# A change to a kernel

A Trainium2 kernel in raw Bass. Each change is traced through the code before it is run; then its result is given, and at the end why.

## The inputs

The reference program's inputs, by name, type and shape:

~~~text
x: float32 [4, 1024, 1024]
ctx_1024: float32 [4, 1024, 512]
L0_attn_w_qkv: float32 [1024, 3072]
L0_attn_w_out: float32 [1024, 1024]
L0_xattn_Wq: float32 [128, 512]
L0_xattn_bq: float32 [128]
L0_xattn_Wk: float32 [128, 512]
L0_xattn_bk: float32 [128]
L0_ffn_select_weight: float32 [8, 1024, 8]
L0_ffn_select_mean_diff: float32 [8, 1024]
L0_ffn_imp_center: float32 [8]
L0_ffn_imp_slope: float32 [8]
L0_ffn_lora_update: float32 [8, 1024, 8]
L0_ffn_lora_degen: float32 [8, 1024, 8]
L0_ffn_bias_w: float32 [8, 1024]
L0_ffn_debias_w: float32 [8, 1024]
~~~

## The kernel

This version passes the check below. Parts that the changes do not touch are left out, as marked.

~~~python
from contextlib import ExitStack
import concourse.bass as bass
from concourse import mybir
F32 = mybir.dt.float32
F32R = mybir.dt.float32r
BF16 = mybir.dt.bfloat16
F16 = mybir.dt.float16
I32 = mybir.dt.int32
ALU = mybir.AluOpType
ACT = mybir.ActivationFunctionType
AX_X = mybir.AxisListType.X
P = 128
BATCH, SEQ, DM = 4, 1024, 1024
HEADS, HD = 16, 64
PAIRS = HEADS // 2
TB = SEQ // P
KC = DM // P
CTX, CD = 512, 128
CC = CTX // P
CQ = SEQ // 4
EXPERTS, SEL, LOW = 8, 8, 8
FW = EXPERTS * SEL + EXPERTS * LOW + EXPERTS
GK = EXPERTS * LOW + EXPERTS
HALF = 512
EPS = 1e-5
PARTS = 4
UP_X, UP_A = 2.0 ** 10, 2.0 ** 14
Q_OUT = 2.0 ** -19
O_OUT = 2.0 ** -14
MASKED = -2.0 ** 110
LEAST = 2.0 ** -40
PE_BODY = """
    S2 P000+ P001+ P002+ S3 P003+ P010+ M1- S4 P011+ P012+ P013+ P100+ S5 P101+ P102+ P103+ P110+ M0 S6
    P111+ P112+ P113+ S7 P200+ P201+ P202+ P203+ P210+ P211+ P212+ S0+ S1+ P213+
"""
DVE_BODY = """
    X0 L70- L71- CL21 R0 X1 L00 L01 X2 R1 WL2+ L10 R2 X3 CL00+ L11 R3 OL1- X4 L20 L21 L30 L31 R4 CL01+
    X5 L40 L41 R5 WL0++ CL10+ L50 X6 OL0 L51 R6 CL11+ L60 L61 X7 WL1++ R7 CL20+
"""
ACT_BODY = """
    E00 E01 CH21 E10 E11 E20 E21 CH00+ E30 E31 OH1- E40 E41 CH01+ E50 E51 CH10+ OH0 E60 E61 CH11+ E70 E71
    CH20+
"""
POOL_BODY = """
    WH2+ H00 H01 H10 H11 H20 H21 H30 H31 H40 H41 WH0++ H50 H51 H60 H61 WH1++ H70 H71
"""
SP_BODY = """
    T0 T1 WI1++ T2 T3 WI2++ T4 T5 WI0+++ T6 T7 V+
"""
PE_TAIL = """
    S2 S3 SC4 M1- S4 G0 S5 G1 M0 S6 G2 S7 G3 N0 N1 N2 M1 N3 B00 B01 B10 B11 B20 B21 B30 B31 N4 B40 B41 N5 B50 N6
    B51 N7 B60 B61 B70 B71 Z00 Z01 Z10 Z11 Z20 F0 Z21 Z30 D0 Z31 U0 F1 Z40 Z41 D1 F2 Z50 U1 Z51 D2 F3 Z60 U2
    D3 F4 Z61 U3 D4 Z70 U4 F5 Z71 D5 F6 P000+ P001+ P002+ P003+ U5 P010+ P011+ P012+ P013+ D6 P100+ P101+
    P102+ P103+ U6 F7 P110+ P111+ P112+ P113+ P200+ P201+ D7 P202+ P203+ P210+ U7 P211+ P212+ P213+ S0+ S1+
"""
DVE_TAIL = """
    X0 L70- L71- CL21 R0 X1 L00 L01 X2 R1 L10 R2 X3 SC4 L11 VL0 VL1 R3 KL JL0 OL1- L20 L21 X4 VL2 QL0 JL1 L30
    L31 VL3 R4 L40 L41 VL4 QL1 JL2 X5 VL5 R5 X6 OL0 L50 L51 VL6 QL2 JL3 R6 X7 VL7 QL3 L60 L61 CX0 R7
    CR0 L70 L71 CX1 CLO0 CR1 CX2 CLO1 CR2 OL1 CX3 CR3 CLO2 CLO3 RA0 LB0 LL0 RA1 LB1 LL1 RA2 LB2 RA3 LB3
    WL0+ CX4 CR4 CLO4 RA4 LB4 WL1+ CX5 CR5 CLO5 CX6 CR6 CLO6 RA5 WL2+ CX7 LB5 CR7 CLO7 RA6 LB6 AB0+ AB1+ AL0+ RA7 LB7 AL1+
    AB2+ XB0 TB0 LL2 AL2+ AB3+ TL0 LL3 XB1 TB1 AL3+ AB4+ GA0 GB0 TL1 LL4 XB2 TB2 AL4+ AB5+ WLO0 GA1 TL2 GB1
    LL5 XB3 TB3 Y0 AL5+ AB6+ WLO1 GA2 TL3 GB2 LL6 XB4 TB4 Y1 AL6+ AB7+ WLO2 GA3 TL4 GB3 LL7 XB5 TB5 Y2 AL7+
    WLO3 GA4 TL5 GB4 XB6 Y3 TB6 WLO4 GA5 TL6 GB5 Y4 XB7 WLO5 TB7 GA6 GB6 Y5 TL7 CL00+ CL01+ WLO6 GA7 CL10+
    GB7 Y6 CL11+ WL0++ CL20+ WLO7 Y7 CL21+ WL1++
"""
ACT_TAIL = """
    E00 E01 CH21 E10 E11 E20 E21 KH JH0 E30 E31 OH1- QH0 JH1 E40 E41 QH1 JH2 E50 E51 OH0 E60 E61 QH2 JH3 E70
    E71 QH3 CE0 CE1 CE2 OH1 CE3 LX0 LX1 LX2 CE4 CE5 CE6 CE7 AX0+ AX1+ AX2+ TX0 LX3 AX3+ TX1
    LX4 AX4+ GE0 TX2 WHI0 LX5 AX5+ GE1 TX3 WHI1 LX6 AX6+ GE2 TX4 WHI2 LX7 AX7+ GE3 TX5 WHI3 GE4 TX6 WHI4
    GE5 WHI5 TX7 GE6 CH00+ CH01+ WHI6 CH10+ GE7 CH11+ CH20+ WHI7 CH21+
"""
POOL_TAIL = """
    H00 H01 H10 H11 H20 H21 VH0 VH1 H30 H31 VH2 VH3 H40 H41 VH4 VH5 H50 H51 VH6 VH7 H60 H61 H70 H71 CHI0 CHI1 CHI2 CHI3 LS0 LH0 LS1 LH1 LS2 LS3 WH0+ CHI4 LS4 WH1+ CHI5 CHI6 WH2+ LS5 CHI7 LS6 AS0+ AS1+ AH0+ LS7
    AH1+ AS2+ LH2 AH2+ TS0 AS3+ TH0 LH3 AH3+ TS1 AS4+ TH1 LH4 AH4+ TS2 AS5+ TH2 LH5 AH5+ TS3 AS6+ TH3 LH6
    AH6+ TS4 AS7+ TH4 LH7 AH7+ TS5 TH5 TS6 TH6 TS7 TH7 WH0++ WH1++
"""
SP_TAIL = """
    VI0 VI1 T0 KI JI0 T1 T2 JI1 VI2 T3 VI3 JI2 VI4 T4 VI5 JI3 VI6 T5 VI7
    T6 T7 RI0 RI1 WI0+ WI1+     CT0 CT1 CT2 CT3 LT0 LT1 RI2 RI3 RI4 WI2+ CT4 RI5 CT5 CT6 RI6 CT7 RI7 AI0+ AI1+ AI2+ AT0+ AT1+ AI3+ LT2 AT2+
    TT0 AI4+ LT3 AT3+ TT1 AI5+ LT4 AT4+ AI6+ TT2 LT5 YO0 AT5+ AI7+ TT3 LT6 YO1 AT6+ TT4 LT7 YO2 AT7+ TT5
    YO3 TT6 YO4 TT7 WI0++ YO5 WI1++ YO6 WI2++ YO7 V+ WI0+++
"""
PE_START = """
    CS SC0 SC1 P000+ P001+ P002+ P003+ P010+ P011+ P012+ P013+ SC2 P100+ P101+ P102+ P103+ P110+ P111+ P112+ P113+
    SC3 P200+ P201+ P202+ P203+ P210+ P211+ P212+ P213+ S0+ S1+
"""
DVE_START = """
    AB0+ AB1+ CS SR00 SR01 AL0+ AB2+ SR02 AL1+ AB3+ SR03 AL2+ AB4+ SR04 AL3+ AB5+ SR05 AL4+ AB6+ SR06 AL5+ AB7+
    SR07 AL6+ AL7+ SC1 WL0+ SR10 SR11 SR12 CL00+ SR13 SR14 SR15 CL01+ SR16 SR17 SC2 WL1+ SR20 SR21 SR22 CL10+
    SR23 SR24 SR25 CL11+ SR26 SR27 SC3 WL2+ WL0++ CL20+ CL21+ WL1++
"""
ACT_START = """
    AX0+ AX1+ AX2+ AX3+ AX4+ AX5+ AX6+ AX7+ CH00+ CH01+ CH10+ CH11+ CH20+ CH21+
"""
POOL_START = """
    AS0+ AS1+ AH0+ AH1+ AS2+ AH2+ AS3+ AH3+ AS4+ AH4+ AS5+ AH5+ AS6+ AH6+ AS7+ AH7+ WH0+ WH1+ WH2+ WH0++ WH1++
"""
SP_START = """
    AI0+ AI1+ CS SI00 SI01 SI02 AI2+ AT0+ SI03 AI3+ AT1+ SI04 AI4+ AT2+ SI05 AI5+ AT3+ SI06 AI6+ AT4+ SI07 AI7+ AT5+
    WI0+ SI10 SI11 AT6+ AT7+ SI12 SI13 SI14 SI15 SI16 SI17 WI1+ SI20 SI21 SI22 SI23 SI24 SI25 SI26 SI27 WI2+
    WI0++ WI1++ V+ WI2++ WI0+++
"""
def steps(text):
    order = []
    for word in text.split():
        name = word.rstrip("+-")
        kind = name.rstrip("0123456789")
        order.append((kind, tuple(int(c) for c in name[len(kind):]), word.count("+") - word.count("-")))
    return order
def decoder_layer(nc, x, w_qkv, w_out, ctx_t, w_ctx, b_ctx, w_ffn, v_ffn, w_up, center, slope, out):
    es = ExitStack()
    with es:
        def sem(name):
            return es.enter_context(nc.semaphore(name))
        def sems(names):
            return [sem(n) for n in names.split()]
        def sb(stack, name, shape, dt=F32):
            return stack.enter_context(nc.sbuf_tensor(name, shape, dt))
        ident = sb(es, "ident", [P, P])
        ident_bf = sb(es, "ident_bf", [P, P], BF16)
        mask_bf = sb(es, "mask_bf", [P, P], BF16)
        ffn16 = sb(es, "ffn16", [P, 2, KC, FW], F16)
        up_hi = sb(es, "up_hi", [GK, DM], F32R)
        up_lo = sb(es, "up_lo", [GK, DM], F32R)
        ffn_c = sb(es, "ffn_c", [P, FW])
        center_b = sb(es, "center_b", [P, EXPERTS])
        slope_b = sb(es, "slope_b", [P, EXPERTS])
        rank = sb(es, "rank", [P, EXPERTS])
        neg_half = sb(es, "neg_half", [P, 1])
        bias_c = sb(es, "bias_c", [P, 2])
        tile_max = sb(es, "tile_max", [P, 40])
        part_max = sb(es, "part_max", [P, 8])
        whole_max = sb(es, "whole_max", [P, 8])
        least_max = sb(es, "least_max", [P, 8])
        power = sb(es, "power", [P, 8])
        inverse = sb(es, "inverse", [P, 8])
        up_w = sb(es, "up_w", [P, 8])
        back = sb(es, "back", [P, 4])
        sc, c_out, c_ffn, c_ffn2 = (back[:, i:i + 1] for i in range(4))
        bn1, bn2, bn3 = (sb(es, f"bn{s}", [P, 2, 2, 6]) for s in (1, 2, 3))
        mv1, mv2, mv3 = (sb(es, f"mv{s}", [P, TB, 2]) for s in (1, 2, 3))
        ve1, ve2, ve3 = (sb(es, f"ve{s}", [P, TB]) for s in (1, 2, 3))
        rs1, rs2, rs3 = (sb(es, f"rs{s}", [P, TB]) for s in (1, 2, 3))
        sh1, sh2, sh3 = (sb(es, f"sh{s}", [P, TB]) for s in (1, 2, 3))
        peak, low, den, den_s, rden = (sb(es, n, [P, 2, 2 * TB]) for n in ("peak", "low", "den", "den_s", "rden"))
        c_peak, c_low, c_den, c_den_s, c_rden = (
# ... lines 147 to 182 left out
        t2 = pn[:, 1, :].rearrange("p (s h k t) -> p s h k t", s=2, h=2, k=KC)
        w_raw = sb(es, "w_raw", [P, 2, KC * P])
        with ExitStack() as s2:
            wc_raw = sb(s2, "wc_raw", [P, 2, CC, CD])
# ... lines 187 to 201 left out
        ps_s = es.enter_context(nc.psum_tensor("ps_s", [P, 2, DM], F32))
        ps_p = es.enter_context(nc.psum_tensor("ps_p", [P, 2, HALF], F32))
        ps_o = es.enter_context(nc.psum_tensor("ps_o", [P, 2, HALF], F32))
# ... lines 205 to 208 left out
        scan_ok, sc_part, sc_turn, sc_step, sc_ok = sems(
            "scan_ok sc_part sc_turn sc_step sc_ok")
        w_in = [sem(f"w_in{s}") for s in range(2)]
        wo_in = [sem(f"wo_in{s}") for s in range(2)]
        wh_ok, w_ok, woh_ok, wo_ok = sems("wh_ok w_ok woh_ok wo_ok")
        part_ok, ch_ok, c_ok, v_in = sems("part_ok ch_ok c_ok v_in")
        s_ok, peak_ok, low_ok, e_ok, den_ok, r_ok, h_ok, l_ok = sems(
# ... lines 216 to 237 left out
        OF_PAIR = set("WI WH WL P CH CL V S X E H L T R M OH OL".split())
        def walk(engine, attend, rest):
            for kind, args, off in starts[engine]:
                if kind in OF_PAIR:
                    attend(kind, args, off - 1)
                else:
                    rest(kind, args, 0)
            for n in range(BATCH * PAIRS):
                b, p = divmod(n, PAIRS)
                for kind, args, off in (tails if p == PAIRS - 1 else bodies)[engine]:
                    if kind in OF_PAIR:
                        m = n + off
                        if p == 0 and off == 0 and kind in ("CH", "CL"):
                            continue
                        if m // PAIRS == b or p == PAIRS - 1 and 0 <= m < BATCH * PAIRS:
                            attend(kind, args, m)
                    elif b + off < BATCH:
                        rest(kind, args, b + off)
                    if n < PAIRS // 2 and (kind, args) in (("T", (1,)), ("R", (3,))):
                        for i in (2 * n, 2 * n + 1):
                            if engine == "SP":
                                rest("SI", (3, i), 0)
                            elif engine == "DVE":
                                rest("SR", (3, i), 0)
        def rows(j):
            return slice(HD * j, HD * j + HD)
        def half(h):
            return slice(h * HALF, (h + 1) * HALF)
        def block_of(t):
            return slice(t * P, (t + 1) * P)
        def scores(q):
            base = HALF * (q % 2) if q < PARTS else 0
            return slice(base, base + (q + 1) * P)
        def proj_bank(n, h):
            return ps_s[:, 0, half(h)] if n % PAIRS == 0 else ps_p[:, h, :]
        def qk_part(n, t, s, cols):
            return qk16[n % 2][:, (2 * t + s) * SEQ + cols.start:(2 * t + s) * SEQ + cols.stop]
        def pn_part(q, j, s, width):
            at0 = (2 * j + s) * width
            return pn[:, q % 2, at0:at0 + width]
        def probs_part(q, j, width):
            return probs[q % 2][:, j * SEQ:j * SEQ + width]
        def room(q):
            g, i = divmod(q, PARTS)
            return (28 * i, 28) if g else (76 + 12 * i, 12)
        def turned(q):
            at0 = room(q)[0] * P
            return pt[:, at0:at0 + 4 * (q + 1) * P].rearrange("p (a q) -> p a q", q=P)
        def keys_of(g, j, s, kb):
            q, a = max(kb, PARTS * g), 2 * j + s
            at0, step = room(q)
            return bass.AP(pt.tensor, pt.offset + (at0 + a * (q + 1) + kb) * P,
                           [pt.ap[0], [(step + a) * P, PARTS * g + PARTS - q], [1, P]])
        def heads_out(g, s, p):
            return o16[:, PARTS * g:PARTS * g + PARTS, s, p, :]
        def heads_bank(g):
            return ps_o[:, g, :].rearrange("p (t q) -> p t q", q=P)
        with nc.Block() as block:
            @block.sync
            def _(sp):
                def attend(kind, a, n):
                    if kind == "WI":
                        t, = a
                        k = 3 * n + t
                        if k >= 2:
                            sp.wait_ge(w_ok, k - 1)
                        if n % PAIRS == 0 and n > 0 and t < 2:
                            sp.wait_ge(wo_ok, n)
                        sp.dma_start(w_raw[:, k % 2, :], w_qkv[3 * (n % PAIRS) + t].rearrange("p u c d -> p (u c d)")
                                     ).then_inc(w_in[k % 2], 16)
                    elif kind == "T":
                        q, = a
                        sp.wait_ge(l_ok, 2 * (TB * n + q) + 2)
                        if q >= PARTS + 2:
                            sp.wait_ge(m_ok, 2 * n + 1)
                        elif q < PARTS and n > 0:
                            sp.wait_ge(m_ok, 2 * n)
                            if n % PAIRS == 0:
                                sp.wait_ge(xm_ok, n)
                        sp.dma_start_transpose(turned(q), pn[:, q % 2, 0:4 * (q + 1) * P]).then_inc(t_in[q % 2], 16)
                    elif kind == "V":
                        sp.wait_ge(c_ok, 6 * n + 6)
                        if n >= 2:
                            sp.wait_ge(m_ok, 2 * n - 2)
                        sp.dma_start_transpose(vn[:, n % 2, :, :, :].rearrange("p s k d -> p (s k) d"),
                                               vt16[:, :, :].rearrange("p s d -> p (s d)")).then_inc(v_in, 16)
                def constants():
                    sp.dma_start(ffn_raw[:, :, :], w_ffn.rearrange("(k p) c -> p k c", p=P)).then_inc(set_in, 16)
                    sp.dma_start(vec_raw[:, :, :], v_ffn.rearrange("(k p) c -> p k c", p=P)).then_inc(set_in, 16)
                    sp.dma_start(up_raw[:, :], w_up).then_inc(set_in, 16)
                    sp.dma_start(center_b[:, :], center.broadcast_to([P, EXPERTS])).then_inc(set_in, 16)
                    sp.dma_start(slope_b[:, :], slope.broadcast_to([P, EXPERTS])).then_inc(set_in, 16)
                    sp.dma_start(bias_c[:, :], b_ctx).then_inc(set_in, 16)
                def rest(kind, a, b):
                    if kind == "SI":
                        j, i = a
                        if j < 3:
                            s = 8 * j + i
                            if s >= 16:
                                sp.wait_ge(scan_ok, s - 15)
                            sp.dma_start(scan[s // 8 % 2][:, s % 8, :], w_qkv[3 * i + j].rearrange("p u c d -> p (u c d)")
                                         ).then_inc(scan_in[s % 16], 16)
                        else:
                            if i >= 2:
                                sp.wait_ge(scan_ok, 24 + i - 1)
                            sp.dma_start(wo_scan[:, i % 2, :], w_out[i]).then_inc(wo_scan_in[i % 2], 16)
                        return
                    if kind == "CS":
                        constants()
                        return
                    i, = a if a else (0,)
                    T = TB * b + i
                    if kind == "AI":
                        if T >= 2:
                            sp.wait_ge(a_lo, T - 1)
                        if b > 0 and i < 2:
                            sp.wait_ge(n_lo, TB * b)
                        sp.dma_start(x_in[:, T % 2, :], x[b, i]).then_inc(a_in[T % 2], 16)
                    elif kind == "AT":
                        sp.wait_ge(a_lo, T + 1)
                        if b > 0:
                            sp.wait_ge(out_mm, TB * b)
                        sp.dma_start_transpose(xt[:, :, :, :].rearrange("p s k q -> p (s k) q")[:, :, block_of(i)],
                                               xh1[:, T % 2, :, :].rearrange("p s d -> p (s d)")
                                               ).then_inc(xt_in[T % 2], 16)
                    elif kind == "VI":
                        if i < 2:
                            sp.wait_ge(w_ok, 3 * PAIRS * (b + 1))
                        else:
                            sp.wait_ge(wo_ok, T - 1)
                        sp.dma_start(w_raw[:, i % 2, :], w_out[i]).then_inc(wo_in[i % 2], 16)
                    elif kind == "KI":
                        sp.wait_ge(part_ok, 6 * PAIRS * (b + 1))
                        sp.dma_start(wc_raw[:, :, :, :], w_ctx).then_inc(k_in, 16)
                    elif kind == "JI":
                        if i > 0:
                            sp.wait_ge(j_ok, 4 * b + i)
                        else:
                            sp.wait_ge(v_in, 16 * PAIRS * (b + 1))
                        sp.dma_start(ctx_raw[:, :, :], ctx_t[b, :, :, i * CQ:(i + 1) * CQ]).then_inc(j_in, 16)
                    elif kind == "RI":
                        if i >= 2:
                            sp.wait_ge(x1_ok, T - 1)
                        else:
                            sp.wait_ge(l_ok, 2 * TB * PAIRS * (b + 1))
                        sp.dma_start(x_res[:, i % 2, :], x[b, i]).then_inc(xr_in[i % 2], 16)
                    elif kind == "CT":
                        sp.wait_ge(n_lo, T + 1)
                        sp.wait_ge(m_ok, 2 * PAIRS * (b + 1))
                        sp.dma_start_transpose(at[:, :, :, :].rearrange("p s k q -> p (s k) q")[:, :, block_of(i)],
                                               cn[:, i % 2, :, :].rearrange("p s d -> p (s d)")
                                               ).then_inc(at_in[i % 2], 16)
                    elif kind == "LT":
                        sp.wait_ge(b_lo, T + 1)
                        if i >= 2:
                            sp.wait_ge(xm_ok, T - 1)
                        sp.dma_start_transpose(t2[:, i % 2, :, :, :].rearrange("p s k t -> p (s k) t"),
                                               xh2.rearrange("p s d -> p (s d)")).then_inc(t2_in, 16)
                    elif kind == "TT":
                        sp.wait_ge(d_lo, T + 1)
                        if i >= 2:
                            sp.wait_ge(f_mm, T - 1)
                        sp.dma_start_transpose(t3[:, i % 2, :, :, :].rearrange("p s k t -> p (s k) t"),
                                               xh3.rearrange("p s d -> p (s d)")).then_inc(t3_in, 16)
                    elif kind == "YO":
                        sp.wait_ge(y_ok, T + 1)
                        sp.dma_start(out[b, i], x1[:, i, :]).then_inc(y_out, 16)
                walk("SP", attend, rest)
                sp.wait_ge(set_in, 96)
                sp.wait_ge(y_out, 16 * TB * BATCH)
            @block.tensor
            def _(pe):
                def three(ps, lhs, rhs, ks, start=True, stop=True):
                    for k in ks:
                        (lh, ll), (rh, rl) = lhs(k), rhs(k)
                        pe.matmul(ps, lh, rh, start=start and k == ks[0], stop=False)
                        pe.matmul(ps, lh, rl, start=False, stop=False)
                        mm = pe.matmul(ps, ll, rh, start=False, stop=stop and k == ks[-1])
                    return mm
                def attend(kind, a, n):
                    b, p = divmod(n, PAIRS)
                    if kind == "P":
                        t, h, part = a
                        m = 6 * n + 2 * t + h
                        if part == 0:
                            if m >= 2:
                                pe.wait_ge(c_ok, m - 1)
                            if h == 0:
                                pe.wait_ge(w_ok, 3 * n + t + 1)
                            if p == 0 and t == 0:
                                for s in range(2):
                                    pe.wait_ge(xt_in[s], 16 * (4 * b + 2 * h + 2))
                                if b > 0:
                                    pe.wait_ge(x2_ok, TB * b)
                            if p == 1 and t == 0 and b > 0:
                                pe.wait_ge(y_ok, TB * b)
                        mm = three(proj_bank(n, h), lambda c: (w16[:, t, 0, c, :], w16[:, t, 1, c, :]),
# ... lines 435 to 438 left out
                    elif kind == "S":
                        q, = a
                        if q == 0:
                            pe.wait_ge(c_ok, 6 * n + (6 if p == 0 else 4))
                        if q >= PARTS:
                            pe.wait_ge(e_ok, 2 * (TB * n + q))
# ... lines 445 to 461 left out
                    elif kind == "M":
# ... lines 463 to 466 left out
                        if n > 0:
                            pe.wait_ge(o_ok, 2 * n + g - 1)
                        if p == 0 and b > 0:
                            pe.wait_ge(f_g if g == 0 else ll_ok, TB * b)
                        for kb in range(PARTS * g + PARTS):
                            c = max(kb - PARTS * g, 0) * P
                            for vs, s in ((0, 0), (0, 1), (1, 0)):
                                for j in range(2):
                                    mm = pe.matmul(ps_o[rows(j), g, c:HALF], vn[:, n % 2, vs, kb, rows(j)],
                                                   keys_of(g, j, s, kb), start=kb == 0 and vs == 0 and s == 0,
                                                   stop=kb == PARTS * g + PARTS - 1 and vs == 1)
                        mm.then_inc(m_ok, 1)
                def constants():
                    pe.wait_ge(set_prod, 1)
                    pe.wait_ge(set_cst, 1)
                    for k in range(KC):
                        mm = pe.matmul(ps_p[:, 0, 0:FW], ones[:, :], ffn_prod[:, k, :], start=k == 0, stop=k == KC - 1)
                    mm.then_inc(set_mm, 1)
                def rest(kind, a, b):
                    if kind == "SC":
# ... lines 487 to 489 left out
                        if j == 4:
                            pe.wait_ge(c_ok, 6 * PAIRS)
                        pe.wait_ge(sc_part, j + 1)
                        if j == 0:
# ... lines 494 to 497 left out
                    if kind == "CS":
                        constants()
                        return
                    i, h = a if len(a) == 2 else (a[0], 0)
                    T = TB * b + i
                    if kind == "G":
                        pe.wait_ge(j_ok, 4 * b + i + 1)
                        if i == 0:
                            pe.wait_ge(kl_ok, b + 1)
                            pe.wait_ge(c_ok, 6 * PAIRS * (b + 1))
                        else:
                            pe.wait_ge(ql_ok, 8 * b + 2 * i)
                        for t in range(2):
                            three(ps_p[:, t, 0:CQ], lambda c: (wc_hi[:, t, c, :], wc_lo[:, t, c, :]),
                                  lambda c: (ctx_hi[:, c, :], ctx_lo[:, c, :]), list(range(CC))).then_inc(g_mm, 1)
                    elif kind == "N":
                        if i == 0:
                            pe.wait_ge(ql_ok, 8 * b + 8)
                        else:
                            pe.wait_ge(ce_ok, T)
                        for t in range(2):
# ... lines 519 to 521 left out
                    elif kind == "B":
                        if h == 0:
                            if i == 0:
                                pe.wait_ge(o_ok, 2 * PAIRS * (b + 1))
                                pe.wait_ge(wo_ok, KC * (b + 1))
                            if i < 2:
                                pe.wait_ge(e_ok, 2 * TB * PAIRS * (b + 1))
                            else:
                                pe.wait_ge(x1_ok, T - 1)
                        mm = three(ps_s[:, i % 2, half(h)], lambda c: (o16[:, i, 0, c, :], o16[:, i, 1, c, :]),
# ... lines 532 to 534 left out
                    elif kind == "Z":
                        if h == 0:
# ... lines 537 to 540 left out
                            if i < 2:
                                pe.wait_ge(x1_ok, TB * b + 7 + i)
                            else:
                                pe.wait_ge(x2_ok, T - 1)
                        mm = three(ps_s[:, i % 2, half(h)], lambda c: (t2[:, i % 2, 0, c, :], t2[:, i % 2, 1, c, :]),
# ... lines 546 to 559 left out
                    elif kind == "U":
                        pe.wait_ge(ll_ok, T + 1)
                        if i == 0:
                            pe.wait_ge(ce_ok, TB * (b + 1))
                        else:
                            pe.wait_ge(y_ok, T)
                        for t in range(2):
                            mm = three(ps_p[:, t, :], lambda c: (lt_hi[:, :], lt_lo[:, :]),
                                       lambda c: (up_hi[:, half(t)], up_lo[:, half(t)]), [0])
                        mm.then_inc(u_mm, 1)
                walk("PE", attend, rest)
            @block.scalar
            def _(act):
                def attend(kind, a, n):
                    b, p = divmod(n, PAIRS)
                    if kind == "CH":
                        t, h = a
                        m = 6 * n + 2 * t + h
                        act.wait_ge(part_ok, m + 1)
                        if t < 2:
                            if n >= 2:
                                act.wait_ge(s_ok, TB * (n - 1))
                            if p == 1:
                                act.wait_ge(a_lo, TB * (b + 1))
                            to = qk_part(n, t, 0, half(h))
                        else:
                            if n > 0:
                                act.wait_ge(v_in, 16 * n)
                            to = vt16[:, 0, half(h)]
                        act.activation(to, proj_bank(n, h), ACT.Copy, scale=Q_OUT).then_inc(ch_ok, 1)
                    elif kind == "E":
                        q, j = a
                        Q, w = TB * n + q, (q + 1) * P
                        act.wait_ge(low_ok, Q + 1)
                        if Q >= 2:
                            act.wait_ge(l_ok, 2 * Q - 3 + j)
                        if p == 0 and q < 2:
                            for s in range(2):
                                act.wait_ge(xt_in[s], 16 * 4 * (b + 1))
                            if b > 0:
                                act.wait_ge(y_ok, TB * b)
                        i = 2 * q + j
                        act.activation(probs_part(q, j, w), ps_s[:, j, scores(q)], ACT.Exp, bias=low[:, n % 2, i:i + 1],
                                       scale=sc, accum_out=den[:, n % 2, i:i + 1]).then_inc(e_ok, 1)
                    elif kind == "OH":
                        g, = a
                        act.wait_ge(m_ok, 2 * n + g + 1)
                        if p == 0 and b > 0:
                            act.wait_ge(y_out, 16 * TB * b)
                        if n == 0:
                            act.wait_ge(scan_ok, 24)
                        act.activation(heads_out(g, 0, p), heads_bank(g), ACT.Copy, scale=O_OUT).then_inc(oh_ok, 1)
                def rest(kind, a, b):
                    i, = a if a else (0,)
                    T = TB * b + i
                    if kind == "AX":
                        act.wait_ge(a_sh, T + 1)
                        act.activation(x_in[:, T % 2, :], x_in[:, T % 2, :], ACT.Identity, bias=sh1[:, i:i + 1],
                                       scale=rs1[:, i:i + 1]).then_inc(a_xn, 1)
                    elif kind == "KH":
                        act.wait_ge(k_in, 16 * (b + 1))
                        act.activation(wc_hi[:, :, :, :], wc_raw[:, :, :, :], ACT.Copy).then_inc(kh_ok, 1)
                    elif kind == "JH":
                        act.wait_ge(j_in, 16 * (4 * b + i + 1))
                        if i > 0:
                            act.wait_ge(g_mm, 8 * b + 2 * i)
                        else:
                            act.wait_ge(s_ok, TB * (PAIRS * (b + 1) - 1))
                        act.activation(ctx_hi[:, :, :], ctx_raw[:, :, :], ACT.Copy).then_inc(jh_ok, 1)
                    elif kind == "QH":
                        for t in range(2):
                            act.wait_ge(g_mm, 8 * b + 2 * i + t + 1)
                            act.activation(qk_hi[:, t, i * CQ:(i + 1) * CQ], ps_p[:, t, 0:CQ], ACT.Identity,
                                           bias=bias_c[:, t:t + 1], scale=1.0).then_inc(qh_ok, 1)
                    elif kind == "CE":
                        act.wait_ge(n_low, T + 1)
                        if i < 2:
                            act.wait_ge(s_ok, TB * PAIRS * (b + 1))
                        else:
                            act.wait_ge(n_lo, T - 1)
                        act.activation(c_probs[:, i % 2, :], ps_p[:, :, :].rearrange("p h d -> p (h d)"), ACT.Exp,
                                       bias=c_low[:, i:i + 1], scale=1.0, accum_out=c_den[:, i:i + 1]).then_inc(ce_ok, 1)
                    elif kind == "LX":
                        act.wait_ge(b_sh, T + 1)
                        if i > 0:
                            act.wait_ge(b_lo, T)
                        else:
                            for s in range(2):
                                act.wait_ge(t_in[s], 16 * 4 * PAIRS * (b + 1))
                        act.activation(xn2, x1[:, i, :], ACT.Identity, bias=sh2[:, i:i + 1],
                                       scale=rs2[:, i:i + 1]).then_inc(b_xn, 1)
                    elif kind == "TX":
                        act.wait_ge(d_sh, T + 1)
                        if i >= 2:
                            act.wait_ge(f_x, T - 1)
                        else:
                            act.wait_ge(n_mm, TB * (b + 1))
                        act.activation(xn3[:, i % 2, :], x1[:, i, :], ACT.Identity, bias=sh3[:, i:i + 1],
                                       scale=rs3[:, i:i + 1]).then_inc(d_xn, 1)
                    elif kind == "GE":
                        act.wait_ge(f_z, T + 1)
                        act.activation(g8[:, 5, :], g8[:, 4, :], ACT.Exp, scale=-1.0).then_inc(f_e, 1)
                    elif kind == "WHI":
                        act.wait_ge(l_turn, T + 1)
                        if T > 0:
                            act.wait_ge(u_mm, T)
                        act.activation(lt_hi[:, :], ps_o[0:GK, 1, 0:P], ACT.Copy).then_inc(lt_ok, 1)
                walk("ACT", attend, rest)
            @block.vector
            def _(dve):
                def pair_rest(to, bank, scale, rounded, ok):
                    dve.scalar_tensor_tensor(out=to, in0=bank, scalar=scale, in1=rounded, op0=ALU.mult,
                                             op1=ALU.subtract).then_inc(ok, 1)
                def stats(src, bn, mv, T, ok_bn, ok_mv):
                    for h in range(2):
                        ins = dve.bn_stats(bn[:, T % 2, h, :], src[:, half(h)])
                    ins.then_inc(ok_bn, 1)
                    dve.wait_ge(ok_bn, T + 1)
                    dve.bn_aggr(mv, bn[:, T % 2, :, :].rearrange("p h c -> p (h c)")).then_inc(ok_mv, 1)
                def attend(kind, a, n):
                    b, p = divmod(n, PAIRS)
                    if kind == "WL":
                        t, = a
                        k = 3 * n + t
                        dve.wait_ge(wh_ok, k + 1)
                        pair_rest(w16[:, t, 1, :, :].rearrange("p c d -> p (c d)"), w_raw[:, k % 2, :],
                                  up_w[:, t + 1:t + 2], w16[:, t, 0, :, :].rearrange("p c d -> p (c d)"), w_ok)
                    elif kind == "CL":
                        t, h = a
                        dve.wait_ge(ch_ok, 6 * n + 2 * t + h + 1)
                        if t < 2:
                            hi, lo = (qk_part(n, t, s, half(h)) for s in range(2))
                        else:
                            hi, lo = (vt16[:, s, half(h)] for s in range(2))
                        pair_rest(lo, proj_bank(n, h), Q_OUT, hi, c_ok)
                    elif kind == "X":
                        q, = a
                        Q, r = TB * n + q, slice(2 * q, 2 * q + 2)
                        dve.wait_ge(s_ok, Q + 1)
                        if q < PARTS:
                            dve.tensor_reduce(peak[:, n % 2, 2 * q:2 * q + 1], ps_s[:, 0, scores(q)], AX_X, ALU.max)
                            dve.tensor_reduce(peak[:, n % 2, 2 * q + 1:2 * q + 2], ps_s[:, 1, scores(q)], AX_X,
                                              ALU.max).then_inc(peak_ok, 1)
                        else:
                            dve.tensor_reduce(peak[:, n % 2, r], ps_s[:, :, scores(q)], AX_X,
                                              ALU.max).then_inc(peak_ok, 1)
                        dve.wait_ge(peak_ok, Q + 1)
                        dve.tensor_scalar(low[:, n % 2, r], peak[:, n % 2, r], sc, -1.0, ALU.mult,
                                          ALU.mult).then_inc(low_ok, 1)
                    elif kind == "R":
                        q, = a
                        Q, r = TB * n + q, slice(2 * q, 2 * q + 2)
                        dve.wait_ge(e_ok, 2 * Q + 2)
                        dve.tensor_scalar(den_s[:, n % 2, r], den[:, n % 2, r], 1.0 / UP_A, None,
                                          ALU.mult).then_inc(den_ok, 1)
                        dve.wait_ge(den_ok, Q + 1)
                        dve.reciprocal(rden[:, n % 2, r], den_s[:, n % 2, r]).then_inc(r_ok, 1)
                    elif kind == "L":
                        q, j = a
                        i, w = 2 * q + j, (q + 1) * P
                        dve.wait_ge(h_ok, 2 * (TB * n + q) + j + 1)
                        pair_rest(pn_part(q, j, 1, w), probs_part(q, j, w), rden[:, n % 2, i:i + 1],
                                  pn_part(q, j, 0, w), l_ok)
                    elif kind == "OL":
                        g, = a
                        dve.wait_ge(oh_ok, 2 * n + g + 1)
                        pair_rest(heads_out(g, 1, p), heads_bank(g), O_OUT, heads_out(g, 0, p), o_ok)
                def scale_step(ins, count):
                    ins.then_inc(sc_step, 1)
                    dve.wait_ge(sc_step, count)
                def scale(j):
                    if 1 <= j:
                        dve.wait_ge(scan_ok, 8 * j)
                        dve.tensor_reduce(part_max[:, j:j + 1], tile_max[:, 8 * j - 8:8 * j], AX_X,
                                          ALU.max).then_inc(sc_part, 1)
                    else:
                        dve.tensor_reduce(part_max[:, 0:1], ffn_raw[:, :, :].rearrange("p k c -> p (k c)"), AX_X, ALU.max,
                                          apply_absolute_value=True).then_inc(sc_part, 1)
# ... lines 738 to 772 left out
                STEPS = 13
                def gate_step(ins, T, count):
                    ins.then_inc(f_step, 1)
                    dve.wait_ge(f_step, T * STEPS + count)
# ... lines 777 to 812 left out
                def rest(kind, a, b):
                    if kind == "SR":
                        j, i = a
                        s = 8 * j + i
                        if j < 3:
                            dve.wait_ge(scan_in[s % 16], 16 * (s // 16 + 1))
                            src = scan[s // 8 % 2][:, s % 8, :]
                        else:
                            dve.wait_ge(wo_scan_in[i % 2], 16 * (i // 2 + 1))
                            src = wo_scan[:, i % 2, :]
                        dve.tensor_reduce(tile_max[:, s:s + 1], src, AX_X, ALU.max,
                                          apply_absolute_value=True).then_inc(scan_ok, 1)
                        return
                    i, = a if a else (0,)
                    T = TB * b + i
                    if kind == "SC":
# ... lines 829 to 839 left out
                    elif kind == "VL":
                        dve.wait_ge(woh_ok, T + 1)
                        pair_rest(wo[:, 1, i, :], w_raw[:, i % 2, :], up_w[:, 4:5], wo[:, 0, i, :], wo_ok)
                    elif kind == "KL":
                        dve.wait_ge(kh_ok, b + 1)
# ... lines 845 to 909 left out
            def _(pool):
                def rounded(to, src, scale, ok):
                    pool.tensor_scalar(to, src, scale, 1.0, ALU.mult, ALU.mult).then_inc(ok, 1)
                def sigma(T, mv, ve, rs, sh, ok_mv, ok_ve, ok_rs, ok_sh):
                    pool.wait_ge(ok_mv, T + 1)
                    pool.tensor_scalar(ve, mv[:, 1:2], EPS, UP_X ** -2, ALU.add, ALU.mult).then_inc(ok_ve, 1)
                    pool.wait_ge(ok_ve, T + 1)
                    pool.tensor_tensor(rs, ve, neg_half[:, :], ALU.pow).then_inc(ok_rs, 1)
                    pool.wait_ge(ok_rs, T + 1)
                    pool.tensor_scalar(sh, mv[:, 0:1], rs, -1.0, ALU.mult, ALU.mult).then_inc(ok_sh, 1)
                def attend(kind, a, n):
                    b, p = divmod(n, PAIRS)
                    if kind == "WH":
                        t, = a
                        k = 3 * n + t
                        pool.wait_ge(w_in[k % 2], 16 * (k // 2 + 1))
                        if n == 0:
                            pool.wait_ge(sc_ok, t + 2)
                        if k >= 3:
                            pool.wait_ge(part_ok, 2 * k - 4)
                        if p == 0 and b > 0:
                            pool.wait_ge(g_mm, 8 * b)
                        rounded(w16[:, t, 0, :, :].rearrange("p c d -> p (c d)"), w_raw[:, k % 2, :], up_w[:, t + 1:t + 2],
                                wh_ok)
                    elif kind == "H":
                        q, j = a
                        Q, i, w = TB * n + q, 2 * q + j, (q + 1) * P
                        pool.wait_ge(r_ok, Q + 1)
                        if Q >= 2:
                            pool.wait_ge(t_in[q % 2], 16 * (Q // 2))
                        if p == 0 and q < 2 and b > 0:
                            pool.wait_ge(xm_ok, TB * b)
                        rounded(pn_part(q, j, 0, w), probs_part(q, j, w), rden[:, n % 2, i:i + 1], h_ok)
                def rest(kind, a, b):
                    i, = a
                    T = TB * b + i
                    if kind == "AS":
                        sigma(T, mv1[:, i, :], ve1[:, i:i + 1], rs1[:, i:i + 1], sh1[:, i:i + 1], a_mv, a_ve, a_rs, a_sh)
                    elif kind == "AH":
                        pool.wait_ge(a_xn, T + 1)
                        if T >= 2:
                            pool.wait_ge(xt_in[T % 2], 16 * (T // 2))
                        if i < 2 and b > 0:
                            for s in range(2):
                                pool.wait_ge(at_in[s], 16 * 4 * b)
                        rounded(xh1[:, T % 2, 0, :], x_in[:, T % 2, :], 1.0, a_hi)
                    elif kind == "VH":
                        pool.wait_ge(wo_in[i % 2], 16 * (T // 2 + 1))
                        if i == 0:
                            pool.wait_ge(part_ok, 6 * PAIRS * (b + 1))
                            pool.wait_ge(sc_ok, 5)
                        rounded(wo[:, 0, i, :], w_raw[:, i % 2, :], up_w[:, 4:5], woh_ok)
                    elif kind == "CHI":
                        pool.wait_ge(n_r, T + 1)
                        if i < 2:
                            pool.wait_ge(l_ok, 2 * TB * PAIRS * (b + 1))
                        else:
                            pool.wait_ge(at_in[i % 2], 16 * (T // 2))
                        rounded(cn[:, i % 2, 0, :], c_probs[:, i % 2, :], c_rden[:, i:i + 1], n_hi)
                    elif kind == "LS":
                        sigma(T, mv2[:, i, :], ve2[:, i:i + 1], rs2[:, i:i + 1], sh2[:, i:i + 1], b_mv, b_ve, b_rs, b_sh)
                    elif kind == "LH":
                        pool.wait_ge(b_xn, T + 1)
                        if T > 0:
                            pool.wait_ge(t2_in, 16 * T)
                        rounded(xh2[:, 0, :], xn2, 1.0, b_hi)
                    elif kind == "TS":
                        sigma(T, mv3[:, i, :], ve3[:, i:i + 1], rs3[:, i:i + 1], sh3[:, i:i + 1], d_mv, d_ve, d_rs, d_sh)
                    elif kind == "TH":
                        pool.wait_ge(d_xn, T + 1)
                        if T > 0:
                            pool.wait_ge(t3_in, 16 * T)
                        rounded(xh3[:, 0, :], xn3[:, i % 2, :], 1.0, d_hi)
# ... lines 983 to 1001 left out
def kernel(x, ctx_1024, L0_attn_w_qkv, L0_attn_w_out, L0_xattn_Wq, L0_xattn_bq, L0_xattn_Wk, L0_xattn_bk,
# ... lines 1003 to 1007 left out
    def by_columns(w, n):
        return np.asarray(w).transpose(1, 0, 2).reshape(DM, n)
    w = np.asarray(L0_attn_w_qkv).reshape(2, CC, P, 3, PAIRS, P).transpose(4, 3, 2, 0, 1, 5)
    arrays = {
        "x": np.asarray(x).reshape(BATCH, TB, P, DM),
        "w_qkv": w.reshape(3 * PAIRS, P, 2, CC, P),
        "w_out": np.asarray(L0_attn_w_out).reshape(KC, P, DM),
        "ctx_t": np.asarray(ctx_1024).transpose(0, 2, 1).reshape(BATCH, CC, P, SEQ).transpose(0, 2, 1, 3),
        "w_ctx": np.stack([np.asarray(m).T.reshape(CC, P, CD) for m in (L0_xattn_Wq, L0_xattn_Wk)]).transpose(2, 0, 1, 3),
# ... lines 1017 to 1027 left out
    args = [nc.dram_tensor(f"in_{n}", a.shape, mybir.dt.from_np(a.dtype), kind="ExternalInput").ap()
            for n, a in arrays.items()]
    out = nc.dram_tensor("out", (BATCH, TB, P, DM), F32, kind="ExternalOutput").ap()
# ... lines 1031 to 1034 left out
~~~

## The check

Each version is built for the chip and then run in the instruction-level simulator with its race detector on. The run must end, and the outputs must be finite and agree with the reference within bounds. A version can fail by a data race, a semaphore race, a deadlock, NaN or inf, wrong values, a read of memory that it has not written, or a refusal by the build. The simulator fills memory that was never written with NaN and refuses most reads of bytes that still belong to an earlier tile.

## Change 1, to the kernel above

~~~diff
--- before.py
+++ after.py
@@ -38,14 +38,14 @@
     X5 L40 L41 R5 WL0++ CL10+ L50 X6 OL0 L51 R6 CL11+ L60 L61 X7 WL1++ R7 CL20+
 """
 ACT_BODY = """
-    E00 E01 CH21 E10 E11 E20 E21 CH00+ E30 E31 OH1- E40 E41 CH01+ E50 E51 CH10+ OH0 E60 E61 CH11+ E70 E71
-    CH20+
+    E00 E01 CH21 E10 E11 E20 E21 CH00+ E30 E31 WI1++ OH1- E40 E41 CH01+ E50 E51 CH10+ OH0 E60 E61 WI2++ CH11+
+    E70 E71 CH20+ WI0+++
 """
 POOL_BODY = """
     WH2+ H00 H01 H10 H11 H20 H21 H30 H31 H40 H41 WH0++ H50 H51 H60 H61 WH1++ H70 H71
 """
 SP_BODY = """
-    T0 T1 WI1++ T2 T3 WI2++ T4 T5 WI0+++ T6 T7 V+
+    T0 T1 T2 T3 T4 T5 T6 T7 V+
 """
 PE_TAIL = """
     S2 S3 SC4 M1- S4 G0 S5 G1 M0 S6 G2 S7 G3 N0 N1 N2 M1 N3 B00 B01 B10 B11 B20 B21 B30 B31 N4 B40 B41 N5 B50 N6
@@ -64,10 +64,10 @@
     GB7 Y6 CL11+ WL0++ CL20+ WLO7 Y7 CL21+ WL1++
 """
 ACT_TAIL = """
-    E00 E01 CH21 E10 E11 E20 E21 KH JH0 E30 E31 OH1- QH0 JH1 E40 E41 QH1 JH2 E50 E51 OH0 E60 E61 QH2 JH3 E70
-    E71 QH3 CE0 CE1 CE2 OH1 CE3 LX0 LX1 LX2 CE4 CE5 CE6 CE7 AX0+ AX1+ AX2+ TX0 LX3 AX3+ TX1
+    E00 E01 VI0 VI1 CH21 E10 E11 E20 E21 KH JH0 E30 E31 VI2 OH1- QH0 JH1 VI3 E40 E41 VI4 QH1 JH2 VI5 E50 E51 OH0
+    VI6 E60 E61 QH2 JH3 VI7 E70 E71 QH3 WI0+ WI1+ CE0 CE1 CE2 OH1 CE3 LX0 LX1 LX2 CE4 CE5 WI2+ CE6 CE7 AX0+ AX1+ AX2+ TX0 LX3 AX3+ TX1
     LX4 AX4+ GE0 TX2 WHI0 LX5 AX5+ GE1 TX3 WHI1 LX6 AX6+ GE2 TX4 WHI2 LX7 AX7+ GE3 TX5 WHI3 GE4 TX6 WHI4
-    GE5 WHI5 TX7 GE6 CH00+ CH01+ WHI6 CH10+ GE7 CH11+ CH20+ WHI7 CH21+
+    GE5 WHI5 TX7 GE6 CH00+ CH01+ WHI6 CH10+ GE7 CH11+ WI0++ CH20+ WI1++ WHI7 WI2++ CH21+ WI0+++
 """
 POOL_TAIL = """
     H00 H01 H10 H11 H20 H21 VH0 VH1 H30 H31 VH2 VH3 H40 H41 VH4 VH5 H50 H51 VH6 VH7 H60 H61 H70 H71 CHI0 CHI1 CHI2 CHI3 LS0 LH0 LS1 LH1 LS2 LS3 WH0+ CHI4 LS4 WH1+ CHI5 CHI6 WH2+ LS5 CHI7 LS6 AS0+ AS1+ AH0+ LS7
@@ -75,10 +75,10 @@
     AH6+ TS4 AS7+ TH4 LH7 AH7+ TS5 TH5 TS6 TH6 TS7 TH7 WH0++ WH1++
 """
 SP_TAIL = """
-    VI0 VI1 T0 KI JI0 T1 T2 JI1 VI2 T3 VI3 JI2 VI4 T4 VI5 JI3 VI6 T5 VI7
-    T6 T7 RI0 RI1 WI0+ WI1+     CT0 CT1 CT2 CT3 LT0 LT1 RI2 RI3 RI4 WI2+ CT4 RI5 CT5 CT6 RI6 CT7 RI7 AI0+ AI1+ AI2+ AT0+ AT1+ AI3+ LT2 AT2+
+    T0 KI JI0 T1 T2 JI1 T3 JI2 T4 JI3 T5
+    T6 T7 RI0 RI1     CT0 CT1 CT2 CT3 LT0 LT1 RI2 RI3 RI4 CT4 RI5 CT5 CT6 RI6 CT7 RI7 AI0+ AI1+ AI2+ AT0+ AT1+ AI3+ LT2 AT2+
     TT0 AI4+ LT3 AT3+ TT1 AI5+ LT4 AT4+ AI6+ TT2 LT5 YO0 AT5+ AI7+ TT3 LT6 YO1 AT6+ TT4 LT7 YO2 AT7+ TT5
-    YO3 TT6 YO4 TT7 WI0++ YO5 WI1++ YO6 WI2++ YO7 V+ WI0+++
+    YO3 TT6 YO4 TT7 YO5 YO6 YO7 V+
 """
 PE_START = """
     CS SC0 SC1 P000+ P001+ P002+ P003+ P010+ P011+ P012+ P013+ SC2 P100+ P101+ P102+ P103+ P110+ P111+ P112+ P113+
@@ -90,15 +90,16 @@
     SR23 SR24 SR25 CL11+ SR26 SR27 SC3 WL2+ WL0++ CL20+ CL21+ WL1++
 """
 ACT_START = """
-    AX0+ AX1+ AX2+ AX3+ AX4+ AX5+ AX6+ AX7+ CH00+ CH01+ CH10+ CH11+ CH20+ CH21+
+    AX0+ AX1+ AX2+ AX3+ WI0+ WI1+ AX4+ AX5+ AX6+ AX7+ WI2+ CH00+ CH01+ WI0++ CH10+ CH11+ WI1++ CH20+ CH21+ WI2++
+    WI0+++
 """
 POOL_START = """
     AS0+ AS1+ AH0+ AH1+ AS2+ AH2+ AS3+ AH3+ AS4+ AH4+ AS5+ AH5+ AS6+ AH6+ AS7+ AH7+ WH0+ WH1+ WH2+ WH0++ WH1++
 """
 SP_START = """
     AI0+ AI1+ CS SI00 SI01 SI02 AI2+ AT0+ SI03 AI3+ AT1+ SI04 AI4+ AT2+ SI05 AI5+ AT3+ SI06 AI6+ AT4+ SI07 AI7+ AT5+
-    WI0+ SI10 SI11 AT6+ AT7+ SI12 SI13 SI14 SI15 SI16 SI17 WI1+ SI20 SI21 SI22 SI23 SI24 SI25 SI26 SI27 WI2+
-    WI0++ WI1++ V+ WI2++ WI0+++
+    SI10 SI11 AT6+ AT7+ SI12 SI13 SI14 SI15 SI16 SI17 SI20 SI21 SI22 SI23 SI24 SI25 SI26 SI27
+    V+
 """
 def steps(text):
     order = []
@@ -296,16 +297,7 @@
             @block.sync
             def _(sp):
                 def attend(kind, a, n):
-                    if kind == "WI":
-                        t, = a
-                        k = 3 * n + t
-                        if k >= 2:
-                            sp.wait_ge(w_ok, k - 1)
-                        if n % PAIRS == 0 and n > 0 and t < 2:
-                            sp.wait_ge(wo_ok, n)
-                        sp.dma_start(w_raw[:, k % 2, :], w_qkv[3 * (n % PAIRS) + t].rearrange("p u c d -> p (u c d)")
-                                     ).then_inc(w_in[k % 2], 16)
-                    elif kind == "T":
+                    if kind == "T":
                         q, = a
                         sp.wait_ge(l_ok, 2 * (TB * n + q) + 2)
                         if q >= PARTS + 2:
@@ -360,12 +352,6 @@
                         sp.dma_start_transpose(xt[:, :, :, :].rearrange("p s k q -> p (s k) q")[:, :, block_of(i)],
                                                xh1[:, T % 2, :, :].rearrange("p s d -> p (s d)")
                                                ).then_inc(xt_in[T % 2], 16)
-                    elif kind == "VI":
-                        if i < 2:
-                            sp.wait_ge(w_ok, 3 * PAIRS * (b + 1))
-                        else:
-                            sp.wait_ge(wo_ok, T - 1)
-                        sp.dma_start(w_raw[:, i % 2, :], w_out[i]).then_inc(wo_in[i % 2], 16)
                     elif kind == "KI":
                         sp.wait_ge(part_ok, 6 * PAIRS * (b + 1))
                         sp.dma_start(wc_raw[:, :, :, :], w_ctx).then_inc(k_in, 16)
@@ -609,6 +595,15 @@
                         if n == 0:
                             act.wait_ge(scan_ok, 24)
                         act.activation(heads_out(g, 0, p), heads_bank(g), ACT.Copy, scale=O_OUT).then_inc(oh_ok, 1)
+                    elif kind == "WI":
+                        t, = a
+                        k = 3 * n + t
+                        if k >= 2:
+                            act.wait_ge(w_ok, k - 1)
+                        if n % PAIRS == 0 and n > 0 and t < 2:
+                            act.wait_ge(wo_ok, n)
+                        act.dma_start(w_raw[:, k % 2, :], w_qkv[3 * (n % PAIRS) + t].rearrange("p u c d -> p (u c d)")
+                                      ).then_inc(w_in[k % 2], 16)
                 def rest(kind, a, b):
                     i, = a if a else (0,)
                     T = TB * b + i
@@ -616,6 +611,12 @@
                         act.wait_ge(a_sh, T + 1)
                         act.activation(x_in[:, T % 2, :], x_in[:, T % 2, :], ACT.Identity, bias=sh1[:, i:i + 1],
                                        scale=rs1[:, i:i + 1]).then_inc(a_xn, 1)
+                    elif kind == "VI":
+                        if i < 2:
+                            act.wait_ge(w_ok, 3 * PAIRS * (b + 1))
+                        else:
+                            act.wait_ge(wo_ok, T - 1)
+                        act.dma_start(w_raw[:, i % 2, :], w_out[i]).then_inc(wo_in[i % 2], 16)
                     elif kind == "KH":
                         act.wait_ge(k_in, 16 * (b + 1))
                         act.activation(wc_hi[:, :, :, :], wc_raw[:, :, :, :], ACT.Copy).then_inc(kh_ok, 1)
~~~

### Trace

**1. Hunks, in order.**
- `ACT_BODY` gains `WI1++` after `E31`, `WI2++` after `E61` and `WI0+++` at the end. `SP_BODY` loses the same three.
- `ACT_TAIL` gains `VI0`..`VI7`, `WI0+ WI1+ WI2+`, `WI0++ WI1++ WI2++`, `WI0+++`. `SP_TAIL` loses them.
- `ACT_START` gains `WI0+`..`WI0+++`. `SP_START` loses them.
- The `WI` and `VI` branches move from `sp` to `act`. They touch `w_raw[:, 0..1]`, `w_in`, `wo_in`, `w_ok`, `wo_ok`, with the same addresses, waits and increments.

**2. Legality and dispatch.** `act.dma_start` copies DRAM to SBUF without cast or transpose. The Trainium skill's DMA page allows plain DMAs from ACT (HWDGE), and says a transpose next to ordinary DMAs needs nothing. The printed `dma_start_transpose` calls all stay on `sp`. `WI` is in `OF_PAIR`, so it reaches `attend`; `VI` is not, so it reaches `rest`, where `i, = a` unpacks one index. Every `WI` and `VI` word on the SP lists is gone, so nothing is issued twice.

**3. Slot reuse.** `WI` k writes slot k%2 after `act.wait_ge(w_ok, k - 1)`, that is after `WL` k-2, which itself waited `wh_ok` k-1. Both readers of the slot are done. For k=2: `w_ok`≥1. `VI` i≥2 waits `wo_ok`≥T-1, the low half of i-2. `VI0` and `VI1` wait for all 24(b+1) `WL`. `WI0+` and `WI1+` of the next batch wait `wo_ok`≥8(b+1). Two DMAs on one `w_in[s]` or `wo_in[s]` are never in flight together, since k+2 is issued only after k was consumed. All unchanged in content.

**4. Start, ACT now blocking.** Can ACT wait on something behind itself?
- `WI0+ WI1+`: k=0,1, no waits.
- `WI2+` needs `w_ok` 1. `WL0+` needs `WH0+`, after `AH7+`, which needs `AX7+`; that precedes `WI2+` on ACT.
- `WI0++` k=3 needs `w_ok` 2, `WL1+`, after `CL00+ CL01+`; their `CH00+ CH01+` precede it.
- `WI1++` k=4 needs 3, `WL2+`, after `CL10+ CL11+`; `CH10+ CH11+` precede it. `WH2+` needs `w_in[0]`≥32, from `WI2+`.
- `WI2++` k=5 needs 4: `WL0++`, just after `WL2+`, fed by `WI0++`.
- `WI0+++` k=6 needs 5: `WL1++`, after `CL20+ CL21+`, whose `CH` are earlier. `WH1++` needs `w_in[0]`≥48, from `WI1++`.

Every wait looks backwards.

**5. A body, n with all indices in the batch.**
- `WI1++`: k=3n+7 needs `w_ok` 3n+6, `WL2+`. On DVE `WL2+` stands before `X3`, and `E31` needs `X3` through `low_ok`. It is already satisfied. The data for that `WL2+` came from `WI2++` one body earlier.
- `WI2++`: k=3n+8 needs 3n+7, `WL0++`, which stands before `X6`; `E60 E61` precede it on ACT.
- `WI0+++`: k=3n+9 needs 3n+8, `WL1++`, after `X7`, `CL11+`, `L61`. `WH1++` needs `w_in` of k=3n+7, this body's `WI1++`, and `part_ok`≥6n+10. `L61` needs `H61`, then `R6`, `E61` and an earlier `T`. None of it sits behind the end of `ACT_BODY`.

At p=5 the filter drops `WI0+++` (m=8b+8); at p=6 it drops all three; the tail issues them.

**6. Tail, the first `VI`s.** `VI0 VI1` need 24(b+1) `WL`; the last is `WL2+` in body p=6, so they do not hold back `CH21`. `VI2`, after `E31`, needs `VL0`. On DVE that follows `X3 SC4 L11`, and it needs `VH0`, behind `H21`. `H20` needs `T0`, which waits `m_ok`≥2n, so it needs PE `M1-`, which follows `SC4`. Does that close a ring? DVE `SC4` precedes `L11`; before it only `L10` among this pair's low halves has been asked for, and `H10` needs no `T` of this pair. `E31` itself needs `L11` (`l_ok`≥16n+4). `M1-` needs, in its printed lines, `o_ok`≥2(n-1), met in body n-1. Nothing printed there needs ACT beyond `E31`, so `VI2` proceeds. The rest of `M` and `SC` is among lines left out.

**7. Tail, `VI3` to `VI7`.** POOL stalls at `VH3` before `H40`, so a late `VI` could ring.
- `VI3` comes after `JH1`, which needs `JI1`, behind `T2`, so `L21`, `H21`. `H40` is not in it. `QH0` needs `G0`, so `JL0`, after `VL1`; `VI3`'s own wait is met.
- `VI4` needs `VL2`, after `X4`, fed by `VH2`.
- `VI5`, after `JH2`, needs `VL3`; `JI2` is behind `T3`, so `L31`, `H31`, ahead of `VH3`. `VH5` needs `VI5`, and DVE asks for `VL5` only after `X5`.
- `VI6` needs `VL4`, before `X5`, already met by `E50`.
- `VI7`, after `JH3`, needs `VL5`. `JI3` is behind `T4`, so `L41`, while `VH7` holds back only `H60` onward. `JL3` stands before `VL7`.

No ring appears.

**8. Tail, `WI` of the next batch.** `WI0+ WI1+` follow `QH3` and need `VL7`, which needs `VI7`, earlier on ACT. `WI2+` (k=24(b+1)+2) needs `WL0+`; DVE has `WL0+` before `CX4`, and `CE4` precedes `WI2+`, so it is met. `WH2+` follows `CHI6`, which needs `CE6`, behind `WI2+`, but `WI2+` needs only `WL0+`. `WI0++` and `WI1++` need `WL1+`, `WL2+`, both before `CX7`. `WI2++` needs `WL0++`, after `Y6` and `CL11+`: `WHI6` and `CH11+` are earlier. `WI0+++` needs `WL1++`, after `CL21+` and `Y7`; `CH21+` and `WHI7` are just before it. At b=3, m≥32 is filtered.

**9. Waits SP lost.** Could a remaining SP DMA have leaned on the removed `w_ok`/`wo_ok` waits? `SI30`, `SI31` carry no wait, but follow `T1`, whose `l_ok`≥4 is a DVE event after `WL1++` of the start. `KI` waits `part_ok` 48(b+1), and those matmuls waited on `w_ok`. `RI0` waits `l_ok` 128(b+1), after `VL7` on DVE. `CT` waits `n_lo`, later still. For these DMAs the remaining orders subsume the removed ones. ACT never touches `w_raw`, so the DMA running past ACT's activations harms nothing.

**10. Weighing.** The riskiest new access is `VI2` on ACT, which stalls softmax until `VL0`; the line that closes it is the DVE order `X3 SC4 L11 VL0`, with `E31` already past `L11`. The remaining doubt is in the unprinted `SC` and `M` lines. The forecast is a pass.

Verdict before the run: it passes the check (chance of passing: 93 in 100).

### Result

The version passed the check. It also gave the right result on a Trainium2 chip.

## Why change 1 passed

A near version deadlocked:

~~~text
DeadlockException: Deadlock detected!
simulate(): machine quiescent with 45 timeline(s) still parked — deadlock:
  core 0 I-17819: parked on SemWait { wait: SyncWait { sync_type: semaphore, id: 134, ant_name: Some("w_ok"), wait_mode: sem_ge_imm, wait_value: Some(25), wait_reg: None }, receive_overhead_ns: 4 }
  core 0 I-21594: parked on SemWait { wait: SyncWait { sync_type: semaphore, id: 172, ant_name: Some("b_hi"), wait_mode: sem_ge_imm, wait_value: Some(1), wait_reg: None }, receive_overhead_ns: 7 }
[cut]
~~~

From that version to this one:

~~~diff
--- before.py
+++ after.py
@@ -66,5 +66,5 @@
 ACT_TAIL = """
     E00 E01 VI0 VI1 CH21 E10 E11 E20 E21 KH JH0 E30 E31 VI2 OH1- QH0 JH1 VI3 E40 E41 VI4 QH1 JH2 VI5 E50 E51 OH0
-    VI6 E60 E61 QH2 JH3 VI7 E70 E71 QH3 WI0+ WI1+ CE0 CE1 CE2 OH1 CE3 WI2+ LX0 LX1 LX2 CE4 CE5 CE6 CE7 AX0+ AX1+ AX2+ TX0 LX3 AX3+ TX1
+    VI6 E60 E61 QH2 JH3 VI7 E70 E71 QH3 WI0+ WI1+ CE0 CE1 CE2 OH1 CE3 LX0 LX1 LX2 CE4 CE5 WI2+ CE6 CE7 AX0+ AX1+ AX2+ TX0 LX3 AX3+ TX1
     LX4 AX4+ GE0 TX2 WHI0 LX5 AX5+ GE1 TX3 WHI1 LX6 AX6+ GE2 TX4 WHI2 LX7 AX7+ GE3 TX5 WHI3 GE4 TX6 WHI4
     GE5 WHI5 TX7 GE6 CH00+ CH01+ WHI6 CH10+ GE7 CH11+ WI0++ CH20+ WI1++ WHI7 WI2++ CH21+ WI0+++
~~~

The tightest spot is `WI2+` in `ACT_TAIL`. For the next batch of b=0 it is k=26, and `act.wait_ge(w_ok, k - 1)` asks for 25, the count that `WL0+` reaches. `DVE_TAIL` places `LL0` and `LL1` before `WL0+`. These low halves need POOL's `LH0` and `LH1`, which wait on `b_xn` from ACT's `LX0` and `LX1`.

The near version put `WI2+` directly after `CE3`, ahead of `LX0`. Its message shows `w_ok` parked at 25 and `b_hi` at 1. The engines are not named, but the likely pair is ACT at `WI2+` and DVE at `LL0`. The ring is `WI2+`, `WL0+`, `LL0`, `LH0`, `LX0`, and back behind `WI2+` in ACT's instruction order.

The line `CE3 LX0 LX1 LX2 CE4 CE5 WI2+` breaks it: ACT issues what DVE needs for `WL0+` before it waits. `CE5` also follows `CX5` on DVE, which stands after `WL0+` and `WL1+`, so the wait should already be met there. The producer of `n_low` is left out. `WL2+` comes later on DVE, so `WI2+` can still feed it. The rule comes from the code: a wait moved into an engine's list blocks everything behind it. The message confirms it.

The trace in hindsight. The forecast was right. Step 8 decided it: "DVE has `WL0+` before `CX4`, and `CE4` precedes `WI2+`" separates this version from the near one, where `CE4` came after `WI2+`. One clause of step 6 is false: before `SC4`, `DVE_TAIL` asks for `L00` and `L01` as well as `L10`. `H00` and `H01` need no `T` of this pair either, so the conclusion of step 6 stands. Step 8 did not walk the chain ahead of `WL0+` (`LL0`, `LH0`, `LX0`), which is the one that the near run closed into a ring, and step 10 gave `VI2` as the riskiest access. Step 8 also leans on the left-out line that raises `n_low`. Step 6 left the hidden parts of `M` and `SC` open; the pass settles that they close no ring here.

To carry over. When DMA issues with semaphore waits move onto a compute engine's ordered list, follow each wait back through everything ahead of its producer on the other engines, and check that none of it needs an instruction standing behind the wait.
